# A change to a kernel

A Trainium2 kernel in raw Bass. Each change is traced through the code before it is run; then its result is given, and at the end why.

## The inputs

From the reference program:

~~~python
kernel_name = 'mk_metaformer_d4_conv_nhwc128_r4_2532b5'
~~~

The reference program's inputs, by name, type and shape:

~~~text
x: float32 [1, 128, 128, 32]
L0_conv_ln_in_w: float32 [32]
L0_conv_ln_in_b: float32 [32]
L0_conv_Wga: float32 [32, 32]
L0_conv_bga: float32 [32]
L0_conv_Wla: float32 [32, 32]
L0_conv_bla: float32 [32]
L0_conv_Wgb: float32 [32, 32]
L0_conv_bgb: float32 [32]
L0_conv_Wlb: float32 [32, 32]
L0_conv_blb: float32 [32]
L0_conv_ln_o_w: float32 [32]
L0_conv_ln_o_b: float32 [32]
L0_conv_Wgo: float32 [32, 32]
L0_conv_bgo: float32 [32]
L0_conv_Wlo: float32 [32, 32]
L0_conv_blo: float32 [32]
L0_ffn_gate_w: float32 [16, 32]
L0_ffn_gate_b: float32 [16]
L0_ffn_weight1: float32 [16, 33, 128]
L0_ffn_weight2: float32 [16, 129, 32]
L1_conv_mask: float32 [1, 128, 128]
L1_conv_w_ap: float32 [32, 32]
L1_conv_b_ap: float32 [32]
L1_conv_w_ag: float32 [32, 32]
L1_conv_b_ag: float32 [32]
L1_conv_w_bp: float32 [32, 32]
L1_conv_b_bp: float32 [32]
L1_conv_w_bg: float32 [32, 32]
L1_conv_b_bg: float32 [32]
L1_conv_w_g: float32 [32, 32]
L1_conv_b_g: float32 [32]
L1_conv_w_z: float32 [32, 32]
L1_conv_b_z: float32 [32]
L1_conv_ln_in_w: float32 [32]
L1_conv_ln_in_b: float32 [32]
L1_conv_ln_out_w: float32 [32]
L1_conv_ln_out_b: float32 [32]
L1_ffn_W: float32 [32, 32]
L1_ffn_V: float32 [32, 32]
L1_ffn_gamma: float32 [32]
L1_ffn_beta: float32 [32]
L2_conv_W: float32 [9, 32, 32]
L2_ffn_W: float32 [32, 32]
L2_ffn_V: float32 [32, 32]
L2_ffn_gamma: float32 [32]
L2_ffn_beta: float32 [32]
L3_conv_norm_g: float32 [32]
L3_conv_norm_b: float32 [32]
L3_conv_w1: float32 [32, 64]
L3_conv_b1: float32 [64]
L3_conv_w2: float32 [32, 64]
L3_conv_b2: float32 [64]
L3_conv_wg: float32 [32, 32]
L3_conv_bg: float32 [32]
L3_conv_onorm_g: float32 [32]
L3_conv_onorm_b: float32 [32]
L3_conv_wo: float32 [32, 32]
L3_conv_bo: float32 [32]
L3_ffn_router_w: float32 [32, 8]
L3_ffn_router_b: float32 [8]
L3_ffn_expert_w: float32 [8, 32, 32]
L3_ffn_expert_b: float32 [8, 32]
~~~

## The kernel

This version passes the check below. Parts that the changes do not touch are left out, as marked.

~~~python
from contextlib import ExitStack
import concourse.bass as bass
from concourse import mybir
from concourse.alu_op_type import AluOpType as ALU
F32 = mybir.dt.float32
I32 = mybir.dt.int32
BF16 = mybir.dt.bfloat16
ACT = mybir.ActivationFunctionType
AX = mybir.AxisListType
N = 128
C = 32
G, S = 4, 32
NC = N * C
GC = G * C
BANK = 512
Q = 8
LAG = 2
LOADS = 4
SQ = S // Q
# ... lines 20 to 25 left out
HALF_ROWS = G * C // 2
# ... lines 27 to 41 left out
EPS, EPS_C = 1e-5, 1e-6
TRIS = ("L0", "L1", "L3")
# ... lines 44 to 70 left out
class Stage:
    def __init__(self, name, src, dst, scratch, eps, e2):
        self.name, self.s, self.at = name, {}, {}
# ... lines 74 to 79 left out
        self.wbank = self.wcol = 0
def build(nc, x_d, par_d, row_d, mask_d, w1_d, w2_d, w2l_d, out_d):
    with ExitStack() as ctx:
        def sb(name, shape, dt=F32):
            return ctx.enter_context(nc.sbuf_tensor(name, shape, dt))
        def sem(name):
            return ctx.enter_context(nc.semaphore(name))
        XR = sb("x_rows", [N, NC])
        XC = sb("x_cols", [N, NC])
        Z = sb("z", [N, NC])
        SQR = sb("squares", [N, NC])
        ZT = sb("z_t", [GC, S, N])
        AB = sb("ab", [N, 2 * NC])
        BT = ZT
        GATE = sb("gate", [N, NC])
        SIG = sb("sig", [N, SLOTS, 2 * GC])
        TMP = sb("tmp", [N, 2, 2 * BANK])
        par = sb("par", [GC, NPAR])
        row = sb("row", [1, NROW])
# ... lines 99 to 104 stand in the diff
        e16 = sb("e16", [E0, SEG, E0])
        m4 = sb("m4", [N, G])
        m2 = sb("m2", [N, 2])
        m8 = sb("m8", [N, SEG])
        cent = sb("cent", [GC, GC])
        same32 = sb("same32", [N, G, C])
        same16 = sb("same16", [N, SEG, E0])
        shift = sb("shift", [N, N])
        eps = sb("eps", [N, 4])
# ... lines 114 to 120 stand in the diff
        lnb_at = {l: sb(f"lnb_at_{l}", [C, GC]) for l in TRIS}
        last = sb("last", [C, G, C])
        gate_cent = sb("gate_cent", [GC, E0])
        fold = sb("fold", [GC, GC])
        gw = sb("gw", [GC, 2, N])
        PSUM = ctx.enter_context(nc.psum_tensor("psum", [N, 8 * BANK], F32))
        def bank(b, cols=BANK, n=1):
            return PSUM[:, b * BANK:b * BANK + (n - 1) * BANK + cols]
        def blocks(t):
            return t[:, 0:NC].rearrange("p (g s c) -> p g s c", g=G, s=S)
        def pcol(name, rows=GC):
            a, n = PAR[name]
            return par[0:rows, a:a + n]
        def prow(name):
            a, n = ROW[name]
            return row[0:1, a:a + n]
        ABt = AB[:, :].rearrange("p (a c n) -> p a c n", a=2, c=C)
        x_in = [sem(f"x_in{q}") for q in range(LOADS)]
        par_first = sem("par_first")
        par_in = sem("par_in")
        out_stored = sem("out_stored")
        const_pool = sem("const_pool")
        const_dve = sem("const_dve")
        const_act = sem("const_act")
        X_LOADED = [[(x_in[q * LOADS // Q], 16 * G)] for q in range(Q)]
        families = {
# ... lines 147 to 156 stand in the diff
        }
        shared = {}
        def stage(name, kinds, own="", src=None, dst=None, scratch=None, eps=0, e2=0.0):
            L = Stage(name, src, dst, scratch, eps, e2)
            for kind in kinds.split():
                if kind not in shared:
                    shared[kind] = [0, {}]
                    for word in families[kind].split():
                        shared[kind][1][word.split(":")[0]] = sem(f"{kind}_{word.split(':')[0]}")
                before, sems = shared[kind]
                shared[kind][0] += 1
# ... lines 168 to 176 left out
        t0 = stage("L0", "norm weights ones tri", "bt_ps bt_act bt_dve", src=XC, scratch=XR, eps=0, e2=EPS)
        f0 = stage("F0", "scale turn", "w_gate w_dve lg_ps lg_act pad best top neg cand_ps cand fin mk_ps mk sel exp esum tot_ps tot w wt_ps"
                   " wt_act wt_dve pool_ps pl plt_ps plt h_ps h o_ps outm_ps outm y_ps done", src=XC, eps=1, e2=0.0)
        t1 = stage("L1", "norm weights ones tri", src=XC, scratch=XR, eps=0, e2=EPS)
        r1 = stage("R1", "scale turn rec", "g_ps g_y0 g_y1 g_edge_ps g_edge g_turned", src=XC, eps=1, e2=0.0)
        v1 = stage("V1", "turn_x", src=XC, dst=XR)
        sc = stage("SC", "norm turn", "pads w_dve w_pool conv row0 row1 kept size chk chk_ps flag g_conv g_row0 g_row1 g_turned"
                   " y_ps done", src=XR, eps=2, e2=0.0)
        v2 = stage("V2", "turn_x", src=XR, dst=XC)
        r2 = stage("R2", "scale turn rec", "g_ps g_y0 g_y1 g_edge_ps g_edge g_turned", src=XC, eps=1, e2=0.0)
        t3 = stage("L3", "norm weights ones tri", src=XC, scratch=XR, eps=0, e2=EPS)
        f3 = stage("F3", "norm ones turn", "w_dve w_pe rank hot rt_ps top diff sg e_ps e_mul e_half e_last e_quart e_sum done", src=XC, eps=1, e2=0.0)
        x_done = lambda L: [(L.s["done"], L.at["done"] + S // 4)]
        x_chunks = lambda L: [[(L.s["done"], L.at["done"] + q + 1)] for q in range(Q)]
# ... lines 191 to 193 left out
        t1.ready = [[(f0.s["done"], min(2 * (q % 4) + 2 + SEGI * (q // 4), SEGI // 2))] for q in range(Q)]
        r1.ready = x_chunks(t1)
        v1.ready = x_done(r1)
        sc.ready = [turned(v1)] * Q
        v2.ready = x_done(sc)
        r2.ready = [turned(v2)] * Q
        t3.ready = x_chunks(r2)
        f3.ready = x_chunks(t3)
        for L in (t0, t1, t3, f3):
            L.function = ACT.Sigmoid
        f0.function = ACT.Exp
        f0.outputs_of, r1.outputs_of = t0, t1
        t3.banks_free = x_done(r2)
        f3.early_banks_free = [(t3.s["o_mul"], t3.at["o_mul"] + S // 4 - 2)]
        f3.banks_free = [(t3.s["o_mul"], t3.at["o_mul"] + S // 4)]
        def ln_parts():
            return [stats[:, k, :].rearrange("p (q s g) -> p q s g", q=Q, g=G) for k in (0, 3)]
        def ln_moment(q, k):
            return moments[:, q, :, k].rearrange("p (s g) -> p s g", g=G)
        def over_c(t):
            return t.unsqueeze(3).to_broadcast([N, SQ, G, C])
        def by_block(t):
            return t[:, 0:NC].rearrange("p (s g c) -> p s g c", g=G, s=S)
        LN_STEPS = Q + LAG
        def last_channel(L):
            return C - 1 if "one" in L.s else C
        def ln_dve_step(dve, L, u):
            X4 = by_block(L.src) if L is sc else blocks(L.src).rearrange("p g s c -> p s g c")
            Z4 = by_block(Z)
            STD, RSTD = ln_parts()
            q, before = u, u - 1
            if 0 <= q < Q:
                wait_all(dve, L.ready[q])
                for s in range(SQ):
                    for g in range(0, G, 2):
                        k = s * G + g
                        m = dve.bn_stats(moments[:, q, k:k + 2, :].rearrange("p k m -> p (k m)"),
                                         X4[:, SQ * q + s, g:g + 2, :].rearrange("p g c -> p c g"))
                m.then_inc(L.s["moments"], 1)
            if 0 <= before < Q:
                r, c = slice(SQ * before, SQ * u), last_channel(L)
                dve.wait_ge(L.s["std"], L.at["std"] + before + 1)
                dve.reciprocal(RSTD[:, before], STD[:, before]).then_inc(L.s["rstd"], 1)
                if "centred" not in L.s:
                    return
                dve.wait_ge(L.s["moments"], L.at["moments"] + before + 1)
                dve.tensor_tensor(Z4[:, r, :, 0:c], X4[:, r, :, 0:c],
                                  ln_moment(before, 1).unsqueeze(3).to_broadcast([N, SQ, G, c]), ALU.subtract)\
                    .then_inc(L.s["centred"], 1)
        def ln_act_step(act, L, u):
            STD, _ = ln_parts()
            q = u
            if 0 <= q < Q:
                act.wait_ge(L.s["moments"], L.at["moments"] + q + 1)
                act.activation(STD[:, q], ln_moment(q, 2), ACT.Sqrt, bias=eps[:, L.eps:L.eps + 1],
                               scale=(1.0 + L.e2) / C).then_inc(L.s["std"], 1)
                if q == Q - 1 and L.function is not None:
                    warm_table(act, L.function)
            q = u - LAG
            if 0 <= q < Q:
                act.wait_ge(L.s["zt_ps"], L.at["zt_ps"] + q + 1)
                dst = ZT[:, 4 * q:4 * q + 4, :]
                if L is sc:
                    dst = RIN[:, :, 4 * q:4 * q + 4].rearrange("p i n -> p n i")
                if L is r1 or L is r2:
                    dst = ZTIME[:, :, 4 * q:4 * q + 4].rearrange("p n s -> p s n")
                act.activation(dst, bank(q % 2).rearrange("p (s n) -> p s n", s=4), ACT.Copy).then_inc(L.s["zt"], 1)
        def ln_pool_step(pool, L, u):
            q = u - 1
            if 0 <= q < Q:
                Z4, r, c = by_block(Z), slice(SQ * q, SQ * (q + 1)), last_channel(L)
                if "centred" in L.s:
# ... lines 266 to 273 left out
                pool.tensor_tensor(Z4[:, r, :, 0:c], values[:, r, :, 0:c],
                                   RSTD[:, q].unsqueeze(3).to_broadcast([N, SQ, G, c]), ALU.mult).then_inc(L.s["z"], 1)
        def ln_dve(dve, L):
            for u in range(LN_STEPS):
                ln_dve_step(dve, L, u)
        def ln_act(act, L):
            warm_table(act, ACT.Sqrt)
            act.wait_ge(const_pool, POOL_CONSTS)
            for u in range(LN_STEPS):
                ln_act_step(act, L, u)
        def ln_pool(pool, L):
            for u in range(LN_STEPS):
# ... lines 286 to 293 left out
        def turn_pe(pe, L, b, src, ps="zt_ps", act="zt_act", dve="zt_dve"):
# ... lines 295 to 299 left out
        def turn_copy(eng, L, b, dst, done, ps="zt_ps"):
            eng.wait_ge(L.s[ps], L.at[ps] + b + 1)
            if b % 2:
                eng.tensor_copy(dst, bank(b % 2)).then_inc(L.s[done], 1)
            else:
                eng.activation(dst, bank(b % 2), ACT.Copy).then_inc(L.s[done], 1)
        AS_FREED = [6, 7, 2, 3, 4, 5]
        def wait_output_read(pe, L, b):
            T = L.outputs_of
            if T is not None and b % 2 == 0 and b < 6:
                pe.wait_ge(T.s["o_mul"], T.at["o_mul"] + S // 4 - 2 + b // 2)
        def block_of(t):
            return lambda s: t[:, s * GC:(s + 1) * GC]
        def turn_z_pe(pe, L, b):
# ... lines 314 to 318 left out
            for k in range(4):
                m = pe.transpose(bank(b % 2)[:, k * N:(k + 1) * N], block_of(Z)(4 * b + k), ident[:, :])
# ... lines 321 to 339 left out
        def consts_dve(dve):
            dve.wait_ge(const_pool, POOL_CONSTS)
            i3 = ident[:, :]
            dve.tensor_reduce(d32[:, :], i3.rearrange("p (g c) -> p c g", g=G), AX.X, ALU.add).then_inc(const_dve, 1)
            dve.tensor_reduce(m4[:, :], i3.rearrange("p (g c) -> p g c", g=G), AX.X, ALU.add).then_inc(const_dve, 1)
            dve.tensor_reduce(d16[:, :], i3.rearrange("p (s e) -> p e s", e=E0), AX.X, ALU.add).then_inc(const_dve, 1)
            dve.tensor_reduce(m8[:, :], i3.rearrange("p (s e) -> p s e", e=E0), AX.X, ALU.add).then_inc(const_dve, 1)
            dve.wait_ge(const_dve, 4)
            g_c = [N, G, C]
            dve.tensor_scalar(cent[:, :].rearrange("p (g c) -> p g c", g=G), m4[:, :].unsqueeze(2).to_broadcast(g_c),
                              -1.0 / C, None, ALU.mult).then_inc(const_dve, 1)
            dve.wait_ge(const_dve, 5)
            dve.tensor_tensor(cent[:, :], cent[:, :], ident[:, :], ALU.add).then_inc(const_dve, 1)
# ... lines 353 to 358 left out
            dve.wait_ge(const_dve, 10)
            dve.tensor_tensor(fold[:, :], fold[:, :], ident[:, :], ALU.add).then_inc(const_dve, 1)
            dve.tensor_tensor(m2[:, :], m4[:, 0:2], m4[:, 2:4], ALU.add).then_inc(const_dve, 1)
        def fold_biases(pe, out, w, b, lnb_at=None, w0=None):
            pe.matmul(out, fold[:, :], w, start=True, stop=False)
            if lnb_at is not None:
                pe.matmul(out, lnb_at, w0, start=False, stop=False)
            return pe.matmul(out, last[0:1, :, :], b, start=False, stop=True)
        def by_groups(w, k):
            shape = [GC, k, G, C]
# ... lines 369 to 374 stand in the diff
            dve.tensor_scalar(wotmp[l][:, GC:], pcol(f"{l}_wo"), pcol(f"{l}_low"), None, ALU.mult).then_inc(sm, 1)
            dve.tensor_scalar(lnb_at[l][:, :], last[:, :, :].rearrange("p g c -> p (g c)"), pcol(f"{l}_lnb", C), None,
                              ALU.mult).then_inc(sm, 1)
            dve.wait_ge(sm, L.at["w_half"] + 2)
            dve.tensor_tensor(wotmp[l][:, 0:GC].rearrange("p (g c) -> p g c", g=G),
                              wotmp[l][:, GC:].unsqueeze(1).to_broadcast([GC, G, C]),
                              m4[:, :].unsqueeze(2).to_broadcast([GC, G, C]), ALU.mult).then_inc(sm, 1)
        def tri_weights2_dve(dve, L):
            l, sm = L.name, L.s["w_dve"]
            dve.wait_ge(L.s["w_pe"], L.at["w_pe"] + 1)
            dve.wait_ge(const_dve, DVE_CONSTS)
# ... lines 386 to 393 stand in the diff
            l = L.name
            pe.wait_ge(const_dve, DVE_CONSTS)
            pe.wait_ge(L.s["w_half"], L.at["w_half"] + TRI_W)
            pe.matmul(bank(L.wbank)[:, 160:192], pcol(f"{l}_lob", C).to_broadcast([C, N]), pcol(f"{l}_wo", C),
                      start=True, stop=False)
            pe.matmul(bank(L.wbank)[:, 160:192], onesf[:, :], prow(f"{l}_bo"), start=False, stop=True)
            pe.matmul(bank(L.wbank)[:, 192:320], cent[:, :], wotmp[l][:, 0:GC], start=True, stop=True)
            if L is t0:
# ... lines 402 to 408 stand in the diff
        def slot(s):
            o = slot_bank(s) * BANK
            return PSUM[:, o:o + 2 * BANK].rearrange("p (h f) -> p h f", h=2)[:, :, 0:2 * 5 * C]\
                .rearrange("p h (g w) -> p h g w", g=2)
        def tri_pe(pe, L):
            l = L.name
            def project(s):
                pe.wait_ge(L.s["zt"], L.at["zt"] + (s // 4 + 1 if s < SLOTS - 1 else S // 4))
                if s >= SLOTS:
                    pe.wait_ge(L.s["lin"], L.at["lin"] + s - SLOTS + 1)
                for h in range(2):
                    rows = slice(h * HALF_ROWS, (h + 1) * HALF_ROWS)
                    m = pe.matmul(bank(slot_bank(s) + h, 2 * 5 * C), ZT[rows, s, :], wp[l][rows, :, :],
                                  start=True, stop=True)
                m.then_inc(L.s["proj"], 1)
            ahead = 4 if L.banks_free else 2
# ... lines 425 to 431 stand in the diff
            for s in range(SLOTS - 1, S):
                project(s)
            pe.wait_ge(L.s["lin"], L.at["lin"] + S)
            pe.wait_ge(L.s["zt"], L.at["zt"] + S // 4)
            lhs, rhs = ABt[:, 1], ABt[:, 0]
            if L is t0:
                lhs, rhs = BT, ABt[:, 0]
                for b in range(C // 4):
                    turn_pe(pe, L, b, lambda c: ABt[:, 1, c, :], "bt_ps", "bt_act", "bt_dve")
            for b in range(C // 4):
                if L is t0:
                    pe.wait_ge(L.s["bt_dve" if b % 2 else "bt_act"], L.at["bt_dve" if b % 2 else "bt_act"] + b // 2 + 1)
                if b >= 4:
                    pe.wait_ge(L.s["k_dve" if b % 2 else "k_act"], L.at["k_dve" if b % 2 else "k_act"] + b // 2 - 1)
                for k in range(4):
                    c = 4 * b + k
                    m = pe.matmul(bank(KB[b % 4])[:, k * N:(k + 1) * N], lhs[:, c, :], rhs[:, c, :],
                                  start=True, stop=True)
                m.then_inc(L.s["k_ps"], 1)
            def out_project(b):
                pe.wait_ge(L.s["kt"], L.at["kt"] + b + 1)
                if b >= 3:
                    pe.wait_ge(L.s["o_mul"], L.at["o_mul"] + b - 2)
# ... lines 455 to 461 stand in the diff
            pe.wait_ge(L.s["k_dve"], L.at["k_dve"] + 4)
            for b in range(S // 4):
                if b >= 2:
                    pe.wait_ge(L.s["kt"], L.at["kt"] + b - 1)
                for k in range(4):
                    m = pe.transpose(bank(b % 2)[:, k * N:(k + 1) * N], block_of(Z)(4 * b + k), ident[:, :])
                m.then_inc(L.s["kt_ps"], 1)
                if b >= 1:
                    out_project(b - 1)
# ... lines 471 to 477 stand in the diff
            src = bank(KB[b % 4]).rearrange("p (c g s) -> p c g s", c=4, g=G)
            if b % 2:
                eng.tensor_copy(out, src).then_inc(L.s["k_dve"], 1)
            else:
                eng.activation(out, src, ACT.Copy).then_inc(L.s["k_act"], 1)
        def tri_act(act, L, after):
            for s in range(S):
                act.wait_ge(L.s["proj"], L.at["proj"] + s + 1)
                act.activation(GATE[:, s * GC:(s + 1) * GC].rearrange("p (h g c) -> p h g c", h=2, g=2),
                               slot(s)[:, :, :, 4 * C:], ACT.Sigmoid).then_inc(L.s["gate"], 1)
                if s >= SLOTS:
                    act.wait_ge(L.s["lin"], L.at["lin"] + s - SLOTS + 1)
                act.activation(SIG[:, s % SLOTS, :].rearrange("p (h g w) -> p h g w", h=2, g=2),
                               slot(s)[:, :, :, 0:2 * C], ACT.Sigmoid).then_inc(L.s["sig"], 1)
            if L is t0:
                for b in range(0, C // 4, 2):
                    turn_copy(act, L, b, BT[:, 4 * b:4 * b + 4, :], "bt_act", "bt_ps")
# ... lines 495 to 516 stand in the diff
            return AB[:, :].rearrange("p (w g s) -> p g s w", g=G, s=S)[:, :, s, :]
        def gate_bias(eng, L, b):
            cols = slice(b * BANK, (b + 1) * BANK)
            eng.wait_ge(L.s["gate"], L.at["gate"] + 4 * b + 4)
            eng.tensor_tensor(L.scratch[:, cols].rearrange("p (n c) -> p n c", c=C),
                              GATE[:, cols].rearrange("p (n c) -> p n c", c=C),
                              bo[L.name][:, :].unsqueeze(1).to_broadcast([N, 16, C]), ALU.mult)\
                .then_inc(L.s["xg"], 1)
        def add_x(eng, L, b):
            x = L.scratch[:, b * BANK:(b + 1) * BANK].rearrange("p (s g c) -> p s g c", s=4, g=G)
            eng.wait_ge(L.s["xg"], L.at["xg"] + b + 1)
            eng.tensor_tensor(x, x, blocks(L.src)[:, :, 4 * b:4 * b + 4, :].rearrange("p g s c -> p s g c"), ALU.add)\
                .then_inc(L.s["xb"], 1)
        def masked_product(dve, s):
# ... lines 531 to 535 left out
            m.then_inc(t1.s["lin"], 1)
        def tri_dve(dve, L, after):
            for s in range(S):
                dve.wait_ge(L.s["sig"], L.at["sig"] + s + 1)
                sig = SIG[:, s % SLOTS, :].rearrange("p (h g w) -> p h g w", h=2, g=2)
                if L is t1:
# ... lines 542 to 545 left out
            if L is t0:
                for b in range(1, C // 4, 2):
                    turn_copy(dve, L, b, BT[:, 4 * b:4 * b + 4, :], "bt_dve", "bt_ps")
                    if b == 5:
                        tri_weights1_dve(dve, t1)
                tri_weights1_dve(dve, t3)
            for b in range(1, C // 4, 2):
                k_copy(dve, L, b)
                if L is t0 and b == 1:
                    rec_weights1_dve(dve, r1)
                if L is t0 and b == 3:
# ... lines 557 to 603 stand in the diff
                                       XB[:, b * BANK:(b + 1) * BANK].rearrange("p (s g c) -> p s g c", s=4, g=G),
                                       TMP[:, b % 2, 0:BANK].rearrange("p (s g c) -> p s g c", s=4, g=G), ALU.add)\
                        .then_inc(L.s["done"], 1)
                if after:
                    ln_pool_step(pool, after, t - TRI_LN)
        def turn_x_pe(pe, V):
            src = V.src[:, :].rearrange("p (n c) -> p c n", c=C)
            wait_all(pe, V.ready)
            for b in range(C // 4):
                if b >= 4:
                    pe.wait_ge(V.s["dve" if b % 2 else "act"], V.at["dve" if b % 2 else "act"] + b // 2 - 1)
                for k in range(4):
                    m = pe.transpose(bank(b % 4)[:, k * N:(k + 1) * N], src[:, 4 * b + k, :], ident[:, :])
                m.then_inc(V.s["ps"], 1)
        def turn_x_copy(eng, V, odd):
            dst = V.dst[:, :].rearrange("p (n c) -> p c n", c=C)
            for b in range(odd, C // 4, 2):
                eng.wait_ge(V.s["ps"], V.at["ps"] + b + 1)
                src = bank(b % 4).rearrange("p (c n) -> p c n", c=4)
                if odd:
                    eng.tensor_copy(dst[:, 4 * b:4 * b + 4, :], src).then_inc(V.s["dve"], 1)
                else:
                    eng.activation(dst[:, 4 * b:4 * b + 4, :], src, ACT.Copy).then_inc(V.s["act"], 1)
        LOG = AB[:, 0:SEGT + K0]
        REPL = AB[:, SEGT + K0:2 * (SEGT + K0)]
        PROB = SQR[:, 0:SEGT]
        WGT = SQR[:, SEGT:2 * SEGT]
# ... lines 631 to 643 left out
        def f0_weights_dve(dve):
            v = gw[:, :, :].rearrange("p q (b r e) -> p q b r e", b=G, r=2)
            dve.wait_ge(f0.s["w_gate"], f0.at["w_gate"] + 1)
            for q in range(2):
                dve.tensor_tensor(v[:, q, :, q, :], gate_cent[:, :].unsqueeze(1).to_broadcast([GC, G, E0]),
                                  m4[:, :].unsqueeze(2).to_broadcast([GC, G, E0]), ALU.mult).then_inc(f0.s["w_dve"], 1)
        def f0_pe(pe):
            L = f0
            pe.wait_ge(L.s["w_dve"], L.at["w_dve"] + 2)
            for b in range(-1, S // 4):
                if b + 1 < S // 4:
                    turn_z_pe(pe, L, b + 1)
                if b >= 0:
# ... lines 657 to 659 left out
                    m = pe.matmul(bank(AS_FREED[r]), gw[:, q, :], ZT[:, 4 * b:4 * b + 4, :], start=(q == 0), stop=(q == 1))
                    if q == 1:
                        m.then_inc(L.s["lg_ps"], 1)
            tri_weights_pe(pe, t1)
# ... lines 664 to 673 left out
            zi = Z[:, :].rearrange("p (r i g c) -> p i g r c", r=2, i=SEGI, g=G)
# ... lines 675 to 697 left out
            pe.wait_ge(L.s["plt"], L.at["plt"] + 1)
            pe.wait_ge(L.s["pad"], L.at["pad"] + 2)
            pe.wait_ge(par_in, PAR_LOADS)
            for e in range(E0):
                m = pe.matmul(bank(6)[:, 288 + e:289 + e], w1[:, e, :], hid[0:C + 1, 0, e:e + 1], start=True, stop=True)
            m.then_inc(L.s["h_ps"], 1)
            pe.wait_ge(L.s["h"], L.at["h"] + 1)
            for e in range(E0):
                m = pe.matmul(bank(6)[0:C, 320 + e:321 + e], w2[:, e, :], hid[:, 1, e:e + 1], start=True, stop=True)
            m.then_inc(L.s["o_ps"], 1)
# ... lines 708 to 714 stand in the diff
                    pe.wait_ge(L.s["done"], L.at["done"] + b - 3)
                for k in range(2):
                    i = 2 * b + k
                    m = pe.matmul(bank(2 + b % 4)[:, k * SEG * C:(k + 1) * SEG * C], WGT[:, i * N:(i + 1) * N],
                                  outm[:, :, :], start=True, stop=True)
                m.then_inc(L.s["y_ps"], 1)
        def f0_act(act):
            L = f0
            for b in range(4):
                act.wait_ge(L.s["lg_ps"], L.at["lg_ps"] + b + 1)
                act.activation(LOG[:, b * BANK:(b + 1) * BANK], bank(AS_FREED[b]), ACT.Identity, bias=pcol("gate_b"))\
# ... lines 726 to 743 left out
        def f0_dve(dve):
            L = f0
            for b in range(4):
                dve.wait_ge(L.s["lg_act"], L.at["lg_act"] + b + 1)
                dve.max(best[:, b * K0:(b + 1) * K0], LOG[:, b * BANK:(b + 1) * BANK]).then_inc(L.s["best"], 1)
# ... lines 749 to 770 left out
            dve.tensor_reduce(top[:, 1, :], seg.rearrange("p s k -> p k s"), AX.X, ALU.add).then_inc(L.s["sel"], 1)
            dve.wait_ge(L.s["sel"], L.at["sel"] + 1)
            dve.tensor_tensor(top[:, 2, :], top[:, 1, :], top[:, 0, :], ALU.mult).then_inc(L.s["sel"], 1)
            dve.tensor_scalar(top[:, 3, :], top[:, 1, :], -1.0, FAR, ALU.add, ALU.mult).then_inc(L.s["sel"], 1)
            dve.wait_ge(L.s["sel"], L.at["sel"] + 3)
            dve.tensor_tensor(top[:, 4, :], top[:, 2, :], top[:, 3, :], ALU.add).then_inc(L.s["sel"], 1)
# ... lines 777 to 781 left out
            for b in range(SEGI // 4):
                cols = slice(b * BANK, (b + 1) * BANK)
# ... lines 784 to 803 left out
            dve.tensor_reduce(pool32[:, :], PM.rearrange("p s c -> p c s"), AX.X, ALU.add).then_inc(L.s["pl"], 1)
            dve.wait_ge(L.s["pl"], L.at["pl"] + 2)
            dve.tensor_reduce(small[:, 7:8], pool32[:, :], AX.X, ALU.add).then_inc(L.s["pl"], 1)
# ... lines 807 to 811 left out
            dve.wait_ge(L.s["o_ps"], L.at["o_ps"] + 1)
            dve.tensor_tensor(o2[:, :, :], bank(6)[0:C, 320:320 + E0].unsqueeze(1).to_broadcast([C, SEG, E0]),
                              w2l[:, :].unsqueeze(1).to_broadcast([C, SEG, E0]), ALU.add).then_inc(L.s["plt"], 1)
# ... lines 815 to 819 left out
            for b in range(SEGI // 2):
                dve.wait_ge(L.s["y_ps"], L.at["y_ps"] + b + 1)
                for k in range(2):
                    x = xi[:, 2 * b + k]
                    i = dve.tensor_tensor(x, x, bank(2 + b % 4)[:, k * SEG * C:(k + 1) * SEG * C]
                                          .rearrange("p (s c) -> p s c", s=SEG), ALU.add)
                i.then_inc(L.s["done"], 1)
                if b % 2:
                    ln_dve_step(dve, t1, b // 2)
            for u in range(SEGI // 4, LN_STEPS):
                ln_dve_step(dve, t1, u)
# ... lines 831 to 842 left out
        for L in (r1, r2):
            rec_w[L.name] = {k: sb(f"{L.name}_{k}", [GC, GC]) for k in ("wbd", "wraw", "vt")}
            rec_w[L.name] |= {"wbn": wbn, "wbnt": wbnt}
        def rec_weights1_dve(dve, L):
# ... lines 847 to 849 left out
            dve.tensor_reduce(w_cent[:, 0:1], w, AX.X, ALU.add).then_inc(L.s["w_sum"], 1)
            dve.tensor_tensor(W["vt"][:, :].rearrange("p (g c) -> p g c", g=G),
                              pcol(f"{L.name}_VT").unsqueeze(1).to_broadcast(g_c), groups, ALU.mult).then_inc(L.s["w_half"], 1)
# ... lines 853 to 855 left out
            dve.scalar_tensor_tensor(out=W["wbd"][:, :].rearrange("p (g c) -> p g c", g=G),
                                     in0=w_cent[:, 1:].unsqueeze(1).to_broadcast(g_c), scalar=1.0 / C, in1=groups,
                                     op0=ALU.mult, op1=ALU.mult).then_inc(L.s["w_half"], 1)
        def rec_weights2_dve(dve, L):
            dve.wait_ge(L.s["w_pe"], L.at["w_pe"] + 1)
            dve.tensor_copy(rec_w[L.name]["wraw"][:, :], bank(L.wbank)[:, L.wcol:L.wcol + GC]).then_inc(L.s["w_dve"], 1)
        def rec_weights_pe(pe, L):
            pe.wait_ge(L.s["w_half"], L.at["w_half"] + 2)
            pe.transpose(bank(L.wbank)[:, L.wcol:L.wcol + GC], rec_w[L.name]["wbd"][:, :], ident[:, :])\
                .then_inc(L.s["w_pe"], 1)
        ZTIME = ZT[:, :, :].rearrange("p s f -> p (s f)").rearrange("p (n s) -> p n s", s=S)
# ... lines 867 to 872 left out
        def rec_pe(pe, L):
# ... lines 874 to 878 left out
            pe.wait_ge(L.s["w_dve"], L.at["w_dve"] + 1)
# ... lines 880 to 941 left out
            for b in range(4, S // 4):
                pe.wait_ge(L.s["done"], L.at["done"] + b - 3)
                turn_y(b).then_inc(L.s["y_ps"], 1)
        def rec_act(act, L):
            act.wait_ge(L.s["bnc"], L.at["bnc"] + 1)
            act.activation(mv[:, 6:7], mv[:, 5:6], ACT.Sqrt, bias=eps[:, 1:2]).then_inc(L.s["std1"], 1)
# ... lines 948 to 968 left out
        def rec_pool(pool, L):
            pool.wait_ge(L.s["z"], L.at["z"] + Q)
            for h in range(STREAMS):
                pool.memset(chunks(Y, CHUNK - WARM, h), 0.0).then_inc(L.s[f"step_y{h}"], 1)
        def set_flag(dve, L, differences, bound):
            dve.wait_ge(L.s["chk_ps"], L.at["chk_ps"] + 1)
            dve.tensor_reduce(flag_f[:, :], differences, AX.X, ALU.max).then_inc(L.s["flag"], 1)
            dve.wait_ge(L.s["flag"], L.at["flag"] + 1)
            dve.tensor_scalar(flag_i[:, :], flag_f[:, :], bound, None, ALU.is_gt).then_inc(L.s["flag"], 1)
        def rec_dve(dve, L, after):
            W = rec_w[L.name]
            for b in range(8):
                dve.wait_ge(L.s["wx_ps"], L.at["wx_ps"] + b + 1)
                dve.bn_stats(bns[:, b, :], bank(AS_FREED[b % 6])).then_inc(L.s["wx"], 1)
# ... lines 983 to 990 left out
            dve.tensor_tensor(mv[:, 4:5], mv[:, 3:4], mv[:, 1:2], ALU.add).then_inc(L.s["bn"], 1)
# ... lines 992 to 1016 left out
            dve.tensor_reduce(mv[:, 10:11], moved[:, :, :].rearrange("p b s -> p (b s)"), AX.X, ALU.max,
# ... lines 1018 to 1030 left out
            for b in range(1 + LN_STEPS if after else S // 4):
                if b < S // 4:
                    dve.wait_ge(L.s["y_ps"], L.at["y_ps"] + b + 1)
                    x = X4[:, :, 4 * b:4 * b + 4, :].rearrange("p g s c -> p s g c")
                    dve.tensor_tensor(x, x, bank(4 + b % 4).rearrange("p (s g c) -> p s g c", s=4, g=G), ALU.add)\
                        .then_inc(L.s["done"], 1)
                if after:
                    ln_dve_step(dve, after, b - 1)
# ... lines 1039 to 1046 left out
        def scan_weights_pool(pool):
            pool.memset(toep[:, :, :, :], 0.0).then_inc(sc.s["w_dve"], 1)
            pool.wait_ge(sc.s["w_dve"], sc.at["w_dve"] + 1)
# ... lines 1050 to 1062 left out
        def scan_pool(pool):
            L = sc
            pool.wait_ge(L.s["z"], L.at["z"] + Q)
# ... lines 1066 to 1071 left out
        def scan_pe(pe):
# ... lines 1073 to 1120 left out
            for b in range(4, NB // 4):
                pe.wait_ge(L.s["done"], L.at["done"] + b - 3)
                turn_rows(b).then_inc(L.s["y_ps"], 1)
        def scan_dve(dve):
            L = sc
            dve.wait_ge(L.s["zt"], L.at["zt"] + NB // 4)
            def row_step(off, h):
                return dve.scalar_tensor_tensor(
                    out=scan_rows(SCN[:, :, 1:1 + NB], off + 1, h),
                    in0=bank(2 + h, ROWS_S * NB).rearrange("p (k n) -> p k n", n=NB), scalar=0.0,
                    in1=scan_rows(RIN, off, h), op0=ALU.max, op1=ALU.add)
            for h in range(STREAMS):
                dve.wait_ge(L.s[f"row{h}"], L.at[f"row{h}"] + 1)
            for r, (first, steps, before) in enumerate(ROUNDS):
# ... lines 1135 to 1139 left out
                for k in range(steps):
# ... lines 1141 to 1143 left out
                    if r == 1 and k == 1:
                        dve.tensor_reduce(mv[:, 11:12], kept.rearrange("p k n -> p (k n)"), AX.X, ALU.max,
# ... lines 1146 to 1154 left out
            dve.tensor_reduce(mv[:, 10:11], differ, AX.X, ALU.max, apply_absolute_value=True).then_inc(L.s["chk"], 1)
# ... lines 1156 to 1168 left out
            for b in range(NB // 4):
                dve.wait_ge(L.s["y_ps"], L.at["y_ps"] + b + 1)
                x = XR[:, b * BANK:(b + 1) * BANK]
                dve.tensor_tensor(x, x, bank(4 + b % 4), ALU.add).then_inc(L.s["done"], 1)
# ... lines 1173 to 1177 left out
        M1, M2, DIF, W1S, W2S = (SQR[:, k * N:(k + 1) * N] for k in range(5))
# ... lines 1179 to 1184 left out
        HALVES = Z[:, :].rearrange("p (j e k f) -> p j e k f", j=4, e=E3 // 2, k=2)
        F3_LOGITS_READ = 6
        LOGITS = bank(6, n=2).rearrange("p (n e) -> p n e", e=E3)
        def f3_out(s):
            if s % 2:
                return PSUM[:, 4 * BANK:6 * BANK].rearrange("p (g e c) -> p e g c", g=G, e=E3)
            return PSUM[:, 0:G * BANK].rearrange("p (g f) -> p g f", g=G)[:, :, 0:E3 * C]\
                .rearrange("p g (e c) -> p e g c", e=E3)
        F3_COLS = E3 + E3 * C
        def f3_weights_pool(pool):
            for e in range(E3):
                pool.memset(rank[:, e:e + 1], float(E3 - e)).then_inc(f3.s["rank"], 1)
        def f3_weights_dve(dve):
            L = f3
            dve.wait_ge(L.s["w_pe"], L.at["w_pe"] + 1)
            src = bank(L.wbank)
            dve.tensor_tensor(wr[:, :, :], src[:, 0:E3].unsqueeze(1).to_broadcast([GC, G, E3]),
                              m4[:, :].unsqueeze(2).to_broadcast([GC, G, E3]), ALU.mult).then_inc(L.s["w_dve"], 1)
            dve.tensor_tensor(we[:, :, :], src[:, E3:F3_COLS].unsqueeze(1).to_broadcast([GC, 2, E3 * C]),
                              m2[:, :].unsqueeze(2).to_broadcast([GC, 2, E3 * C]), ALU.mult).then_inc(L.s["w_dve"], 1)
        def f3_weights_pe(pe):
            a, b = PAR["router"][0], ROW["router_b"][0]
            fold_biases(pe, bank(f3.wbank)[:, 0:F3_COLS], par[:, a:a + F3_COLS], row[0:1, b:b + F3_COLS])\
                .then_inc(f3.s["w_pe"], 1)
        def f3_pe(pe):
            L = f3
            pe.wait_ge(L.s["w_dve"], L.at["w_dve"] + 2)
            def route(b):
                pe.wait_ge(L.s["zt"], L.at["zt"] + b + 1)
                for s in range(4 * b, 4 * b + 4):
                    m = pe.matmul(bank(6 + s // 16)[:, s % 16 * G * E3:(s % 16 + 1) * G * E3], ZT[:, s, :], wr[:, :, :],
# ... lines 1216 to 1227 left out
            def expert(s):
                if s >= 2:
                    pe.wait_ge(L.s["e_mul"], L.at["e_mul"] + s - 1)
                if s % 2:
                    for q in range(2):
                        for h in range(2):
                            rows = slice(h * HALF_ROWS, (h + 1) * HALF_ROWS)
                            m = pe.matmul(bank(4 + h)[:, q * E3 * C:(q + 1) * E3 * C], ZT[rows, s, :], we[rows, q, :],
                                          start=True, stop=True)
                else:
                    for g in range(G):
                        rows = slice(g * C, (g + 1) * C)
                        m = pe.matmul(bank(g, E3 * C), ZT[rows, s, :], we[rows, g % 2, :], start=True, stop=True)
                m.then_inc(L.s["e_ps"], 1)
            def add_up(j):
# ... lines 1243 to 1249 left out
                if j >= 2:
                    pe.wait_ge(L.s["done"], L.at["done"] + j - 1)
# ... lines 1252 to 1263 left out
        def f3_act(act):
            L = f3
# ... lines 1266 to 1268 left out
        def f3_dve(dve):
            L = f3
            n = [0]
            sm = L.s["top"]
            def then(ins):
                n[0] += 1
                ins.then_inc(sm, 1)
                dve.wait_ge(sm, n[0])
# ... lines 1277 to 1281 left out
            def choose(logits, m, rm, hot, r, second=False):
                then(dve.tensor_reduce(m, logits, AX.X, ALU.max))
# ... lines 1284 to 1287 left out
                then(dve.tensor_reduce(rm, r, AX.X, ALU.max))
                then(dve.tensor_tensor(hot, r, per_e(rm), ALU.is_equal))
            choose(LOGITS, M1, R1M, RT[1], RANK1)
            then(dve.scalar_tensor_tensor(out=RT[2], in0=RT[1], scalar=-FAR, in1=LOGITS, op0=ALU.mult, op1=ALU.add))
# ... lines 1292 to 1295 left out
            then(dve.tensor_tensor(RT[4], RT[5], RT[3], ALU.add))
# ... lines 1297 to 1303 left out
            def add_pair(j):
                dve.wait_ge(L.s["e_sum"], L.at["e_sum"] + j + 1)
                dve.tensor_tensor(pair_x(j), pair_x(j), bank(6 + j % 2, 2 * GC).rearrange("p (s g c) -> p s g c", s=2, g=G),
                                  ALU.add).then_inc(L.s["done"], 1)
# ... lines 1308 to 1320 left out
        def half_sum(eng, s, done="e_half"):
            halves = WEIGHED[:, s % 4, :].rearrange("p (a e f) -> p a e f", a=2, f=GC)
            eng.tensor_tensor(HALVES[:, s // 2 % 4, :, s % 2, :], halves[:, 0], halves[:, 1], ALU.add)\
                .then_inc(f3.s[done], 1)
        def quarter_sum(eng, j, done="e_quart"):
            halves = HALVES[:, j % 4, :, 1, :]
            eng.tensor_tensor(halves[:, 0:2], halves[:, 0:2], halves[:, 2:4], ALU.add).then_inc(f3.s[done], 1)
        def f3_pool(pool):
            L = f3
# ... lines 1330 to 1339 left out
        for L, b, col in ((t0, 2, 0), (t1, 0, 0), (t3, 1, 0), (f3, 4, 0), (r1, 5, 0), (r2, 5, GC)):
            L.wbank, L.wcol = b, col
        def later_weights_pe(pe):
            tri_weights_pe(pe, t3)
            f3_weights_pe(pe)
            rec_weights_pe(pe, r1)
            rec_weights_pe(pe, r2)
        def later_weights_dve(dve):
            tri_weights2_dve(dve, t1)
            tri_weights2_dve(dve, t3)
            f3_weights_dve(dve)
            rec_weights2_dve(dve, r1)
            rec_weights2_dve(dve, r2)
        block = ctx.enter_context(nc.Block())
        @block.sync
        def _(sp):
# ... lines 1356 to 1368 left out
            for b in range(S // 4):
                sp.wait_ge(f3.s["done"], f3.at["done"] + 2 * b + 2)
# ... lines 1371 to 1374 left out
        def _(pool):
# ... lines 1376 to 1381 left out
            ln_pool(pool, t1)
            tri_pool(pool, t1, r1)
            rec_pool(pool, r1)
            ln_pool(pool, sc)
            scan_pool(pool)
            ln_pool(pool, r2)
            rec_pool(pool, r2)
            ln_pool(pool, t3)
            tri_pool(pool, t3, f3)
            f3_pool(pool)
        @block.scalar
        def _(act):
# ... lines 1394 to 1396 left out
            ln_act(act, t1)
            tri_act(act, t1, r1)
            rec_act(act, r1)
# ... lines 1400 to 1402 left out
            ln_act(act, r2)
            rec_act(act, r2)
            ln_act(act, t3)
            tri_act(act, t3, f3)
            f3_act(act)
        @block.vector
        def _(dve):
# ... lines 1410 to 1413 left out
            for u in range(1, LN_STEPS):
# ... lines 1415 to 1419 left out
            tri_dve(dve, t1, r1)
            rec_dve(dve, r1, None)
# ... lines 1422 to 1425 left out
            ln_dve(dve, r2)
            rec_dve(dve, r2, t3)
            tri_dve(dve, t3, f3)
            f3_dve(dve)
        @block.tensor
        def _(pe):
# ... lines 1432 to 1435 left out
            tri_pe(pe, t1)
            rec_pe(pe, r1)
# ... lines 1438 to 1440 left out
            rec_pe(pe, r2)
            tri_pe(pe, t3)
            f3_pe(pe)
def packed(inputs, np):
    def col(a, rows=N):
        a = np.asarray(a).reshape(-1, 1)
        return np.tile(a, (rows // a.shape[0], 1))
# ... lines 1448 to 1451 left out
    parts = [mat(np.concatenate([i[L0 + n] for n in ("Wga", "Wgb", "Wla", "Wlb", "Wgo")], 1)),
             mat(np.concatenate([i[L1 + n] for n in ("w_ag", "w_bg", "w_ap", "w_bp", "w_g")], 1)),
             mat(np.concatenate([i[L3 + n] for n in ("w2", "w1", "wg")], 1)),
             mat(i[L0 + "Wlo"]), mat(i[L1 + "w_z"]), mat(i[L3 + "wo"])]
# ... lines 1456 to 1460 left out
    for p in ("L1_ffn_", "L2_ffn_"):
        parts += [mat(i[p + "W"]), mat(np.asarray(i[p + "V"]).T), col(i[p + "gamma"]), col(i[p + "beta"])]
    parts += [mat(i[F3 + "router_w"]), mat(np.asarray(i[F3 + "expert_w"]).transpose(1, 0, 2).reshape(C, E3 * C))]
    par = np.concatenate(parts, 1)
    rows = [i[L0 + n] for n in ("bga", "bgb", "bla", "blb", "bgo")]
    rows += [i[L1 + n] for n in ("b_ag", "b_bg", "b_ap", "b_bp", "b_g")]
    rows += [i[L3 + n] for n in ("b2", "b1", "bg")] + [i[L0 + "blo"], i[L1 + "b_z"], i[L3 + "bo"]]
    rows += [i[F3 + "router_b"], np.asarray(i[F3 + "expert_b"]).reshape(-1)]
    row = np.concatenate([np.asarray(r) for r in rows])[None, :]
# ... lines 1470 to 1492 left out
~~~

## The check

Each version is built for the chip and then run in the instruction-level simulator with its race detector on. The run must end, and the outputs must be finite and agree with the reference within bounds. A version can fail by a data race, a semaphore race, a deadlock, NaN or inf, wrong values, a read of memory that it has not written, or a refusal by the build. The simulator fills memory that was never written with NaN and refuses most reads of bytes that still belong to an earlier tile.

## Change 1, to the kernel above

~~~diff
--- before.py
+++ after.py
@@ -99,6 +99,7 @@
         mask = sb("mask", [N, N])
         stats = sb("stats", [N, 4, N])
         moments = sb("moments", [N, Q, SQ * G, 3])
+        k_moments = sb("k_moments", [N, Q, SQ * G, 3])
         ident = sb("ident", [N, N])
         d32 = sb("d32", [N, C])
         d16 = sb("d16", [N, E0])
@@ -114,7 +115,7 @@
         onesf = sb("onesf", [1, N])
         warm_out = sb("warm_out", [1, 32])
         wp = {l: sb(f"wp_{l}", [GC, 2, 5 * C]) for l in TRIS}
-        wo = {l: sb(f"wo_{l}", [GC, 2, GC]) for l in TRIS}
+        wo = {l: sb(f"wo_{l}", [GC, GC]) for l in TRIS}
         bo = {l: sb(f"bo_{l}", [N, C]) for l in TRIS}
         scaled = {l: sb(f"scaled_{l}", [GC, 5 * C]) for l in TRIS}
         wotmp = {l: sb(f"wotmp_{l}", [GC, GC + C]) for l in TRIS}
@@ -147,10 +148,10 @@
             "norm": "moments:8 std:8 rstd:8 centred:8 z:8",
             "scale": "moments:8 std:8 rstd:8 z:8",
             "turn": "zt_ps:8 zt:8",
-            "weights": "w_half:4 w_dve:4 w_pe:1",
+            "weights": "w_half:4 w_dve:3 w_pe:1",
             "ones": "one:8",
             "tri": "zt_ps:8 zt:8 proj:32 sig:32 gate:32 lin:32 k_ps:8 k_act:4 k_dve:4 kt_ps:8 kt:8"
-                   " o_ps:8 o_sq:8 o_sum:8 o_std:8 o_rstd:8 o_rg:8 o_mul:8 xg:8 xb:8 done:8",
+                   " o_ps:8 o_mom:8 o_std:8 o_rstd:8 o_rg:8 o_mul:8 xg:8 xb:8 done:8",
             "turn_x": "ps:8 act:4 dve:4",
             "rec": "w_sum:1 w_cent:1 w_half:2 w_dve:1 w_pe:1 wx_ps:8 wx:8 bn:4 bnc:2 bn_ps:3 std1:1 bnw:5 step_ps:56 step_y0:29 step_y1:29 edge_ps:2"
                    " edge:3 chk:4 chk_ps:1 flag:2 y_ps:8 done:8",
@@ -369,6 +370,7 @@
             return w.rearrange("p (k c) -> p k c", k=k).unsqueeze(2).to_broadcast(shape), \
                 m4[:, :].unsqueeze(1).unsqueeze(3).to_broadcast(shape)
         TRI_W = 4
+        TRI_COPIES = 3
         def tri_weights1_dve(dve, L):
             l, sm = L.name, L.s["w_half"]
             dve.tensor_scalar(scaled[l][:, :], pcol(f"{l}_w"), pcol(f"{l}_lnw"), None, ALU.mult).then_inc(sm, 1)
@@ -386,8 +388,7 @@
             dve.tensor_tensor(wp[l][:, :, :], bank(L.wbank)[:, 0:5 * C].unsqueeze(1).to_broadcast([GC, 2, 5 * C]),
                               m2[:, :].unsqueeze(2).to_broadcast([GC, 2, 5 * C]), ALU.mult).then_inc(sm, 1)
             dve.tensor_copy(bo[l][:, :], bank(L.wbank)[:, 160:192]).then_inc(sm, 1)
-            dve.tensor_copy(wo[l][:, 0, :], bank(L.wbank)[:, 192:320]).then_inc(sm, 1)
-            dve.tensor_copy(wo[l][:, 1, :], cent[:, :]).then_inc(sm, 1)
+            dve.tensor_copy(wo[l][:, :], bank(L.wbank)[:, 192:320]).then_inc(sm, 1)
             if L is t0:
                 dve.tensor_copy(gate_cent[:, :], bank(L.wbank)[:, 320:320 + E0]).then_inc(f0.s["w_gate"], 1)
         def tri_weights_pe(pe, L):
@@ -402,7 +403,7 @@
                 pe.matmul(bank(L.wbank)[:, 320:320 + E0], cent[:, :], pcol("gate"), start=True, stop=True)
             fold_biases(pe, bank(L.wbank)[:, 0:5 * C], scaled[l][:, :], prow(f"{l}_b"), lnb_at[l][:, :], pcol(f"{l}_w", C))\
                 .then_inc(L.s["w_pe"], 1)
-        TRI_LN = 5
+        TRI_LN = 3
         KB = [2, 3, 4, 5]
         def slot_bank(s):
             return 2 * ((s + 1) % SLOTS)
@@ -425,7 +426,7 @@
             for b in range(S // 4):
                 turn_z_pe(pe, L, b)
                 if b == ahead:
-                    pe.wait_ge(L.s["w_dve"], L.at["w_dve"] + TRI_W)
+                    pe.wait_ge(L.s["w_dve"], L.at["w_dve"] + TRI_COPIES)
                     wait_all(pe, L.banks_free)
                 if ahead <= b < ahead + SLOTS - 1:
                     project(b - ahead)
@@ -455,7 +456,7 @@
                 for k in range(4):
                     for h in range(2):
                         rows = slice(h * HALF_ROWS, (h + 1) * HALF_ROWS)
-                        m = pe.matmul(o_bank(b)[:, h, k, :, :], ZT[rows, 4 * b + k, :], wo[l][rows, :, rows],
+                        m = pe.matmul(o_bank(b)[:, h, k, :], ZT[rows, 4 * b + k, :], wo[l][rows, rows],
                                       start=True, stop=True)
                 m.then_inc(L.s["o_ps"], 1)
             pe.wait_ge(L.s["k_act"], L.at["k_act"] + 4)
@@ -471,7 +472,8 @@
             out_project(S // 4 - 1)
         def o_bank(b):
             o = (2 + 2 * (b % 3)) * BANK
-            return PSUM[:, o:o + 2 * BANK].rearrange("p (h s w f) -> p h s w f", h=2, s=4, w=2)
+            return PSUM[:, o:o + 2 * BANK].rearrange("p (h f) -> p h f", h=2)[:, :, 0:4 * HALF_ROWS]\
+                .rearrange("p h (s f) -> p h s f", s=4)
         def k_copy(eng, L, b):
             eng.wait_ge(L.s["k_ps"], L.at["k_ps"] + b + 1)
             out = Z[:, :].rearrange("p (s g c) -> p c g s", g=G, c=C)[:, 4 * b:4 * b + 4]
@@ -495,22 +497,16 @@
             warm_table(act, ACT.Sqrt)
             for b in range(0, C // 4, 2):
                 k_copy(act, L, b)
-            def out_square(b):
-                act.wait_ge(L.s["o_ps"], L.at["o_ps"] + b + 1)
-                act.activation(SQR[:, b * BANK:(b + 1) * BANK].rearrange("p (s h f) -> p h s f", s=4, h=2),
-                               o_bank(b)[:, :, :, 1, :], ACT.Square).then_inc(L.s["o_sq"], 1)
             def out_deviation(b):
-                act.wait_ge(L.s["o_sum"], L.at["o_sum"] + b + 1)
-                act.activation(stats[:, 0, 16 * b:16 * b + 16], stats[:, 2, 16 * b:16 * b + 16], ACT.Sqrt,
+                act.wait_ge(L.s["o_mom"], L.at["o_mom"] + b + 1)
+                act.activation(stats[:, 0, 16 * b:16 * b + 16], k_moments[:, b, :, 2], ACT.Sqrt,
                                bias=eps[:, 1:2], scale=1.0 / C).then_inc(L.s["o_std"], 1)
-            for t in range(TRI_LN + LN_STEPS if after else S // 4 + 2):
+            for t in range(TRI_LN + LN_STEPS if after else S // 4 + 1):
                 if t < S // 4:
                     act.wait_ge(L.s["kt_ps"], L.at["kt_ps"] + t + 1)
                     act.activation(ZT[:, 4 * t:4 * t + 4, :], bank(t % 2), ACT.Copy).then_inc(L.s["kt"], 1)
-                if 1 <= t <= S // 4:
-                    out_square(t - 1)
-                if 2 <= t < S // 4 + 2:
-                    out_deviation(t - 2)
+                if 0 <= t < S // 4:
+                    out_deviation(t)
                 if after:
                     ln_act_step(act, after, t - TRI_LN)
         def to_ab(s):
@@ -557,47 +553,50 @@
                     rec_weights1_dve(dve, r2)
             if L is t0:
                 f0_weights_dve(dve)
-            def out_sum(b):
-                dve.wait_ge(L.s["o_sq"], L.at["o_sq"] + b + 1)
-                dve.tensor_reduce(stats[:, 2, 16 * b:16 * b + 16],
-                                  SQR[:, b * BANK:(b + 1) * BANK].rearrange("p (n c) -> p n c", c=C), AX.X, ALU.add)\
-                    .then_inc(L.s["o_sum"], 1)
+            def out_moments(b):
+                for n in range(0, SQ * G, 2):
+                    k = Z[:, b * BANK + n * C:b * BANK + (n + 2) * C].rearrange("p (g c) -> p c g", g=2)
+                    m = dve.bn_stats(k_moments[:, b, n:n + 2, :].rearrange("p k m -> p (k m)"), k)
+                m.then_inc(L.s["o_mom"], 1)
             def out_inverse(b):
                 dve.wait_ge(L.s["o_std"], L.at["o_std"] + b + 1)
                 dve.reciprocal(stats[:, 3, 16 * b:16 * b + 16], stats[:, 0, 16 * b:16 * b + 16]).then_inc(L.s["o_rstd"], 1)
             def out_gate(b):
+                dve.wait_ge(L.s["o_ps"], L.at["o_ps"] + b + 1)
                 dve.wait_ge(L.s["o_rg"], L.at["o_rg"] + b + 1)
                 if b >= 2:
                     dve.wait_ge(L.s["done"], L.at["done"] + b - 1)
                 dve.tensor_tensor(TMP[:, b % 2, 0:BANK].rearrange("p (s h f) -> p h s f", s=4, h=2),
-                                  o_bank(b)[:, :, :, 0, :],
+                                  o_bank(b),
                                   GATE[:, b * BANK:(b + 1) * BANK].rearrange("p (s h f) -> p h s f", s=4, h=2), ALU.mult)\
                     .then_inc(L.s["o_mul"], 1)
-            for t in range(TRI_LN + LN_STEPS if after else S // 4 + 4):
-                if 4 <= t < S // 4 + 4:
-                    out_gate(t - 4)
-                if 3 <= t < S // 4 + 3:
-                    out_inverse(t - 3)
+            dve.wait_ge(L.s["k_act"], L.at["k_act"] + 4)
+            dve.wait_ge(L.s["k_dve"], L.at["k_dve"] + 4)
+            for t in range(TRI_LN + LN_STEPS if after else S // 4 + 2):
                 if 2 <= t < S // 4 + 2:
-                    out_sum(t - 2)
+                    out_gate(t - 2)
+                if 1 <= t < S // 4 + 1:
+                    out_inverse(t - 1)
+                if 0 <= t < S // 4:
+                    out_moments(t)
                 if after:
                     ln_dve_step(dve, after, t - TRI_LN)
         def tri_pool(pool, L, after):
             X4 = blocks(L.src)
             XB = L.scratch
-            pool.wait_ge(L.s["w_dve"], L.at["w_dve"] + TRI_W)
+            pool.wait_ge(L.s["w_dve"], L.at["w_dve"] + TRI_COPIES)
             for b in range(S // 4):
                 gate_bias(pool, L, b)
                 add_x(pool, L, b)
             pool.wait_ge(L.s["xb"], L.at["xb"] + S // 4)
-            for t in range(TRI_LN + LN_STEPS if after else S // 4 + 4):
-                b = t - 3
+            for t in range(TRI_LN + LN_STEPS if after else S // 4 + 2):
+                b = t - 1
                 if 0 <= b < S // 4:
                     pool.wait_ge(L.s["o_rstd"], L.at["o_rstd"] + b + 1)
                     g = GATE[:, b * BANK:(b + 1) * BANK].rearrange("p (n c) -> p n c", c=C)
                     pool.tensor_tensor(g, g, stats[:, 3, 16 * b:16 * b + 16].unsqueeze(2).to_broadcast([N, 16, C]),
                                        ALU.mult).then_inc(L.s["o_rg"], 1)
-                b = t - 4
+                b = t - 2
                 if 0 <= b < S // 4:
                     pool.wait_ge(L.s["o_mul"], L.at["o_mul"] + b + 1)
                     pool.tensor_tensor(X4[:, :, 4 * b:4 * b + 4, :].rearrange("p g s c -> p s g c"),
@@ -708,7 +707,7 @@
             pe.wait_ge(L.s["plt"], L.at["plt"] + 2)
             pe.matmul(bank(6)[:, 352:352 + C], o2[:, :, :], ident[0:C, 0:C], start=True, stop=True).then_inc(L.s["outm_ps"], 1)
             pe.wait_ge(L.s["outm"], L.at["outm"] + 1)
-            for V, count in ((t1, TRI_W), (t3, TRI_W), (f3, 2), (r1, 1), (r2, 1)):
+            for V, count in ((t1, TRI_COPIES), (t3, TRI_COPIES), (f3, 2), (r1, 1), (r2, 1)):
                 pe.wait_ge(V.s["w_dve"], V.at["w_dve"] + count)
             for b in range(SEGI // 2):
                 if b >= 4:
~~~

### Trace

1. The hunks, in order.
- Hunk 1: new SBUF tensor `k_moments` [128, 8, 16, 3] fp32.
- Hunk 2: `wo` shrinks from [GC, 2, GC] to [GC, GC], for three layers.
- Hunk 3: `w_dve` goes 4 to 3; `o_sq` and `o_sum` are replaced by `o_mom:8`.
- Hunks 4 and 5: `TRI_COPIES = 3`; the copy of `cent` into `wo` goes.
- Hunk 6: `TRI_LN` goes 5 to 3.
- Hunks 7 and 8: PE waits for `TRI_COPIES`; the output matmul writes 64 columns from `wo[l][rows, rows]`.
- Hunk 9: `o_bank` becomes 256 columns in each of two banks.
- Hunk 10: ACT loses `out_square`; `out_deviation(t)` reads `k_moments` after `o_mom`.
- Hunk 11: DVE takes `bn_stats` from Z; gate and inverse move earlier; `out_gate` waits for `o_ps`; Pool lags become 1 and 2.
- Hunk 12: f0's PE waits use `TRI_COPIES`.

2. Space. `k_moments` takes 8*16*3*4 = 1536 bytes per partition. Each `wo` gives back 128*4 = 512 bytes, three of them 1536. The net is zero.

3. Weight counts. `tri_weights2_dve` now increments `w_dve` for `wp`, `bo` and `wo`: three. The family says `w_dve:3`, and the printed waits in `tri_pe`, `tri_pool` and `f0_pe` use 3. `w_half` still has four increments and `TRI_W = 4`. The counts agree.

4. Output matmul. For h=1, `rows` is 64:128; the stationary operand is `ZT[64:128, s, :]`, the moving one `wo[64:128, 64:128]`, both SBUF on the same partitions. `o_bank(b)[:, h, k, :]` is 64 fp32 at column 64k of bank 2+2(b%3)+h. Four slices fill 256 columns, within one bank. The two row tiles use separate banks, which the Trainium skill's PSUM page requires of concurrent row tiles. Reuse: `out_project(3)` waits for `o_mul` + 1, the read by `out_gate(0)`, now the only reader. This closes.

5. Do the new statistics have the right meaning? `k_copy` lays Z out as (s g c). Block b is columns 512b to 512b+511, with 16 groups of 32. For n=0 the view covers two groups interleaved as `p c g`, and six numbers go to `k_moments[:, b, 0:2, :]`, the same form as `ln_dve_step`. Field 2 is used with scale 1/C there as well. The old path squared the K values projected by `cent`, summed, and scaled by 1/C: the same variance. The last pair, n=14, covers columns 448 to 511 of the block. The values agree.

6. Who writes Z before `bn_stats`? ACT and DVE in `k_copy`. DVE waits for `k_act` + 4 and `k_dve` + 4 before the loop, so all eight blocks have landed. Who overwrites block q? Pool's `z` of the next stage for r1. That write waits for `rstd` of q, which needs r1's `std`, r1's `moments`, `done` of t1 for q, `o_mul`, then both `o_ps` and `o_rg`; `o_rg` leads back through `o_rstd` and `o_std` to `o_mom`. Both the DVE and the PE reads of Z are therefore earlier. No race.

7. Are `stats` rows 0 and 3 safe with the smaller `TRI_LN`? The next stage's STD for q occupies the same 16 columns as `out_deviation(q)`. It is written after the next stage's moments of q, which wait for t1's `done` of q; the same chain puts DVE's and Pool's reads first. ACT's reads of `k_moments` are followed by DVE's wait for `o_std`, which orders a later layer's rewrite.

8. DVE against Pool with `TRI_LN = 3`. At DVE trip t=3, `out_gate(1)`, `out_inverse(2)` and `out_moments(3)` come first, then `ln_dve_step(after, 0)` waits for `done` of block 0. Pool issues it at trip 2, after `o_rstd` of block 1 (DVE trip 2) and `o_mul` of block 0 (DVE trip 2). Both are already issued. In general Pool's `done` of t-3 falls in its trip t-1, needing DVE trips up to t-1. No cycle between these two.

9. ACT against PE. The stage taken is t1, for which the block prints `tri_act(act, t1, r1)`, so `after` is r1. ACT's trip t does, in order: `act.wait_ge(L.s["kt_ps"], ...)` and the copy that increments `kt`; `out_deviation(t)`; then `ln_act_step(act, after, t - TRI_LN)`. The latter ends with `q = u - LAG` and, if `0 <= q < Q`, `act.wait_ge(L.s["zt_ps"], L.at["zt_ps"] + q + 1)`. LAG is 2, so q = t - 5.
- Trips 0 to 4: q is negative, no `zt_ps` wait. `kt` reaches 5.
- Trip 5: `kt` reaches 6; `out_deviation(5)`; u=2, so moments 2 of r1 are awaited and come; q=0, so ACT waits for r1's first `zt_ps`.
Before the change q was t - 7, so this wait first came in trip 7, after the `kt` copy of block 7.

10. Can r1's first `zt_ps` arrive during ACT's trip 5? It is PE's transpose of r1's z. PE's stream reads `tri_pe(pe, t1)` and then `rec_pe(pe, r1)`. `tri_pe` takes no next stage; its last loop does transposes of K and `out_project(b - 1)`, then `out_project(S // 4 - 1)`. Its own `zt_ps` belongs to family `tri`, while r1's belongs to `turn`, a different semaphore. So r1's transposes are behind all of t1's output projections.

11. PE's progress with ACT stopped in trip 5. b=6 transposes wait for `kt` + 5, satisfied. `out_project(5)` waits for `kt` + 6, satisfied, and `o_mul` + 3, satisfied. b=7 transposes wait for `kt` + 6, satisfied. `out_project(6)` waits for `kt` + 7. That increment is ACT's copy in trip 6, behind the stopped wait. PE stops there.
ACT waits for PE's r1 transpose, PE waits for ACT's `kt` copy of block 6: a cycle. Each engine has its own in-order instruction stream, and a blocked wait holds what follows it. `kt` is incremented only by ACT in this loop, so no other engine breaks it.

12. Could hidden lines feed this wait? The offsets of `at` are in left-out lines. An offset that let an earlier stage's increments meet this wait would be below r1's own range; the shared count `shared[kind][0] += 1` per stage points to one range per stage. If t0 also runs with a following stage, the same wait is met earlier still. With f3 behind t3, `tri_act(act, t3, f3)` repeats the cycle against `f3_pe`.

13. Weighing. Layout, counts, space and the ordering of Z and `k_moments` close. The fault is the `TRI_LN` of 3: ACT's lag to the next stage's `zt_ps` is 5 trips while PE needs ACT's eight `kt` copies first. It does not depend on timing. The forecast is that ACT and PE wait on each other and the run never ends, with no earlier data fault seen.

Verdict before the run: it deadlocks (chance of passing: 3 in 100).

### Result

The version deadlocked.

~~~text
DeadlockException: Deadlock detected!
simulate(): machine quiescent with 41 timeline(s) still parked — deadlock:
  core 0 I-2304: parked on SemWait { wait: SyncWait { sync_type: semaphore, id: 132, ant_name: Some("tri_o_std"), wait_mode: sem_ge_imm, wait_value: Some(7), wait_reg: None }, receive_overhead_ns: 7 }
  core 0 I-277: parked on SemWait { wait: SyncWait { sync_type: semaphore, id: 133, ant_name: Some("tri_o_rstd"), wait_mode: sem_ge_imm, wait_value: Some(7), wait_reg: None }, receive_overhead_ns: 35 }
[cut]
~~~

## Trying a fix

Steps 9 to 11 found this cycle. In the cut message, `tri_o_std` 7 fits DVE's `out_inverse(6)`, and `tri_o_rstd` 7 fits Pool behind it; both need ACT's trip 6. `TRI_LN + LAG` must reach trip 7, so `TRI_LN` returns to 5.

~~~diff
--- before.py
+++ after.py
@@ -404,5 +404,5 @@
             fold_biases(pe, bank(L.wbank)[:, 0:5 * C], scaled[l][:, :], prow(f"{l}_b"), lnb_at[l][:, :], pcol(f"{l}_w", C))\
                 .then_inc(L.s["w_pe"], 1)
-        TRI_LN = 3
+        TRI_LN = 5
         KB = [2, 3, 4, 5]
         def slot_bank(s):
~~~

ACT then first waits for the next stage's `zt_ps` in trip 7, after its eighth `kt` copy and `out_deviation(7)`, so PE can finish the output projections. DVE's output work ends in trip 9, earlier than before the change, and meets only earlier waits. No count or space total moves. The remaining risk is a fault that the deadlock hid, in the new `bn_stats` reads of Z or a left-out user of the changed names; the printed orderings speak against it. Chance of passing: 90 in 100.

The patched version passed the check.

The pass confirms that the cycle is gone and that no second fault lay behind it in the simulator; the patched version was not run on a chip. It cures the fault but gives up one part of the change: the next stage's two-trip-earlier start on ACT, DVE and Pool. The forecast's "meets only earlier waits" holds only in the sense that other engines satisfy those waits in earlier trips. They are not only the waits that stood before change 1: `out_gate` has its own `o_ps` wait, and DVE waits for `k_act` + 4 and `k_dve` + 4 before the loop.

## Why change 1 failed

A wait on the next stage may stand in an engine's stream only behind every increment that the producer needs first from that engine. Here `tri_pe` consumes all eight `kt` copies before the next stage's transposes. Before the change the lead of 5 plus LAG protected this. The Trainium skill's architecture page gives each engine its own instruction stream, synchronized through semaphores, so a chip would hang too (not run).

The trace in hindsight. Steps 9 to 11 decided it and hold. The printed part of the message shows neither ACT's wait nor PE's; that these two close the cycle is read from the code, and the patch, which moves only `TRI_LN`, bears it out.

Step 5 is false where it says "Field 2 is used with scale 1/C there as well": `ln_act_step` uses `scale=(1.0 + L.e2) / C`, and e2 is EPS for t0. The conclusion about `out_deviation` stands, since the removed path used 1/C.

Step 12 rested on left-out offset lines. Its conditional that t0 would meet the wait earlier is likely borne out by the value 7, which suggests offset 0, so the run likely stopped in t0 and not in the t1 that step 9 took. The call of `tri_act` for t0 is in left-out lines. The failing run shows that no earlier increment released the wait in the stage where it stopped; for a later stage it settles nothing. The patched version's pass bears out the conclusions on layout, counts and space, as far as the simulator checks them.

To carry over. When a change shortens the lead between two interleaved stages on one in-order engine, recompute the trip of every wait on the next stage. Check that each comes after the last increment the producer still needs from that engine before it can make the awaited one, and that the loop range still covers the last block.
